# A change to a kernel

A Trainium2 kernel in raw Bass. Each change is traced through the code before it is run; then its result is given, and at the end why.

## The inputs

From the reference program:

~~~python
kernel_name = 'mk_perceiver_d1_seqx_r4_df94c9'
~~~

The reference program's inputs, by name, type and shape:

~~~text
x: float32 [1, 128, 256]
ctx_1024: float32 [1, 12544, 256]
L0_xattn_ln_l_w: float32 [256]
L0_xattn_ln_l_b: float32 [256]
L0_xattn_ln_c_w: float32 [256]
L0_xattn_ln_c_b: float32 [256]
L0_xattn_Wq: float32 [256, 1024]
L0_xattn_Wkv: float32 [256, 2048]
L0_xattn_Wo: float32 [1024, 256]
L0_xattn_bo: float32 [256]
L0_attn_Wq: float32 [256, 256]
L0_attn_bq: float32 [256]
L0_attn_Aq: float32 [8, 256]
L0_attn_Bq: float32 [256, 8]
L0_attn_Wk: float32 [256, 256]
L0_attn_bk: float32 [256]
L0_attn_Ak: float32 [8, 256]
L0_attn_Bk: float32 [256, 8]
L0_attn_Wv: float32 [256, 256]
L0_attn_bv: float32 [256]
L0_attn_Av: float32 [8, 256]
L0_attn_Bv: float32 [256, 8]
L0_attn_Wo: float32 [256, 256]
L0_attn_bo: float32 [256]
L0_attn_Ao: float32 [8, 256]
L0_attn_Bo: float32 [256, 8]
L0_ffn_weight: float8_e4m3fn [256, 256]
L0_ffn_weight_scale: float32 []
L0_ffn_bias: float32 [256]
~~~

## The kernel

This version passes the check below. Parts that the changes do not touch are left out, as marked.

~~~python
from contextlib import ExitStack
import numpy as np
import concourse.bass as bass
from concourse import mybir
ALU = mybir.AluOpType
ACT = mybir.ActivationFunctionType
AX_X = mybir.AxisListType.X
F32 = mybir.dt.float32
F32R = mybir.dt.float32r
BF16 = mybir.dt.bfloat16
U8 = mybir.dt.uint8
U16 = mybir.dt.uint16
I32 = mybir.dt.int32
FP16 = mybir.dt.float16
P = 128
EPS = 1e-5
FP8_MAX = 448.0
# ... lines 18 to 22 left out
):
    _, N, D = x.shape
    PAIRS = ctx.shape[0]
    H, DH = Wo.shape[1], Wo.shape[0]
    INNER = H * DH
    KD = D // P
    TILES = 2 * PAIRS
    S = TILES * P
    MI = INNER // P
    PASSES = 2
    HP = H // PASSES
    CH = 2
    HC = HP // CH
    CW = HC * P
    IH = INNER // PASSES
    ALL = PASSES * TILES
    SCALE = DH ** -0.5
    MH = MI // PASSES
    CM = MH // CH
    SLOTS = 4
    EXP_LO, EXP_HI = (float(np.float32(np.exp(np.float64(s)))) for s in (-11.0, 11.0))
    AH = 16
    AD = D // AH
    R = aAq.shape[0]
    HT = P // AD
    assert N == P and D == 2 * P and ctx.shape[1:] == (P, 2, D)
    with ExitStack() as stack:
        def sb(name, shape, dt=F32):
            return stack.enter_context(nc.sbuf_tensor(name, shape, dt))
        def sem(name):
            return stack.enter_context(nc.semaphore(name))
        wide = [stack.enter_context(nc.psum_tensor(f"wide{n}", [P, 2, 512], F32)) for n in range(4)]
        bank = [wide[n // 2][:, n % 2, :] for n in range(8)]
        acc = [bank[m][:, :].rearrange("p (a n q) -> p a n q", a=2, n=2) for m in range(MH)]
# ... lines 57 to 63 stand in the diff
        foldT = sb("foldT", [P, KD, D])
        lat = sb("lat", [P, D])
# ... lines 66 to 77 left out
        diff = [sb(f"diff{s}", [P, KD, 2 * P]) for s in range(2)]
        d_hi, d_lo = ([sb(f"{n}{s}", [P, KD, 2 * P], F32R) for s in range(2)] for n in ("d_hi", "d_lo"))
        ex = [sb(f"ex{b}", [P, HP, P]) for b in range(2)]
        ph = [sb(f"ph{b}", [P, HP, 2, P], F32R) for b in range(2)]
        vhl = [sb(f"vhl{b}", [P, HP, 2, DH], F32R) for b in range(2)]
# ... lines 83 to 93 stand in the diff
        f_sum = sb("f_sum", [P, D])
        identb = sb("identb", [P, P], BF16)
        ones_row = sb("ones_row", [1, P])
        neg_half, half_pow = sb("neg_half", [P, 2]), sb("half_pow", [P, 2])
        warm = sb("warm", [P, 1])
        head_mask = sb("head_mask", [P, HT])
        col_all = sb("col_all", [P, 6 * KD])
        lat_w, lat_b, ctx_w, ctx_b, abq_col, abk_col = (col_all[:, n * KD:(n + 1) * KD] for n in range(6))
        neg_w = sb("neg_w", [P, KD])
        stats = sb("stats", [P, 6])
        mv = sb("mv", [P, 2])
        veps = sb("veps", [P, 1])
        rstd = sb("rstd", [P, 1])
        c_stats = [sb(f"c_stats{b}", [P, 6]) for b in range(2)]
        c_mv = [sb(f"c_mv{s}", [P, 2, 2]) for s in range(2)]
        c_rstd = [sb(f"c_rstd{s}", [P, 2]) for s in range(SLOTS)]
        c_veps = [sb(f"c_veps{s}", [P, 2]) for s in range(2)]
# ... lines 111 to 139 stand in the diff
        s_x = sem("x_loaded")
        s_cols = sem("cols_loaded")
        s_wq = [sem(f"wq_half{n}_loaded") for n in range(PASSES)]
        s_wk = [sem(f"wk_half{n}_loaded") for n in range(PASSES)]
        s_wv = [sem(f"wv_half{n}_loaded") for n in range(PASSES)]
        s_wo = sem("wo_loaded")
        s_late = sem("late_weights_loaded")
        s_const = sem("pool_constants_ready")
        s_dstep = sem("dve_step_done")
        s_pstep = sem("pool_step_done")
        s_var = sem("variance_ready")
        s_rstd = sem("rstd_ready")
# ... lines 152 to 164 left out
        s_wvlo = sem("folded_wv_lo_ready")
# ... lines 166 to 180 left out
        s_vlo = sem("values_lo_ready")
        s_scores = sem("scores_ready")
        s_exp = sem("exp_ready")
        s_clip = sem("probs_clipped")
        s_phi = sem("probs_hi_ready")
        s_plo = sem("probs_lo_ready")
        s_den = sem("denominators_added")
# ... lines 188 to 213 stand in the diff
        s_apT2 = sem("self_probsT_bank_2_ready")
        s_apv = sem("self_outputs_computed")
        s_ao = sem("self_outputs_normalised")
# ... lines 217 to 225 stand in the diff
        s_ffn = sem("fp8_linear_computed")
        s_y = sem("y_ready")
        s_out = sem("out_stored")
        LATE = 16 * (1 + 4 * 3 + 2 + 3)
        def row(v):
            return v.rearrange("(a d) -> a d", a=1)
        def rows(w):
            return w.rearrange("(k p) n -> p k n", p=P)
        x_rows = x.rearrange("a n d -> (a n) d")
# ... lines 235 to 241 stand in the diff
            for p in range(PASSES):
                pair(p, 0, 0)
                with eng.Fori(1, 1 + LOOPED, UNROLL) as i:
                    for u in range(UNROLL):
                        pair(p, i + u, 1 + u)
                for i in range(1 + LOOPED, PAIRS):
                    pair(p, i, i)
        def half_1(t, k, a):
            return t[:, k, CH * CW:2 * CH * CW].rearrange("p (c a q) -> p c a q", c=CH, a=2)[:, :, a, :]
# ... lines 251 to 257 stand in the diff
            if isinstance(i, int) and i + ahead >= PAIRS:
# ... lines 259 to 264 left out
        def _(sp):
# ... lines 266 to 294 left out
            def late(dst, src):
# ... lines 296 to 304 stand in the diff
            def pair(p, i, phase):
                gp = p * PAIRS + i
                static = isinstance(i, int)
                ended = static and p == PASSES - 1
                if not (ended and i + 4 >= PAIRS):
                    over = static and i + 4 >= PAIRS
# ... lines 311 to 336 left out
        def _(pool):
# ... lines 338 to 371 left out
            def pair(p, i, phase):
# ... lines 373 to 378 left out
                if not (static and p == 0 and i == 0):
                    pool.wait_ge(s_exp, 2 * CH * gp)
                    pool.wait_ge(s_vlo, 2 * gp)
                if p == 0 and not over:
                    ctx_rstd(gp + 3, s3, s3_4, i + 3)
                else:
# ... lines 385 to 394 stand in the diff
            def mm3(dst, hi, lo, mhi, mlo, start, stop):
                pe.matmul(dst, hi, mhi, start=start, stop=False)
                pe.matmul(dst, hi, mlo, start=False, stop=False)
                return pe.matmul(dst, lo, mhi, start=False, stop=stop)
            def values(p, gp, s, b, first=False):
                g = 2 * gp + b
                if b == 0:
                    pe.wait_ge(s_dlo, gp + 1)
# ... lines 403 to 409 left out
            def scores(p, gp, s, b, c, first=False):
                g = 2 * gp + b
                if not first:
                    pe.wait_ge(s_exp, CH * (g - 1) + c + 1)
                cols = slice((p * CH + c) * CW, (p * CH + c + 1) * CW)
                keys = slice(b * P, (b + 1) * P)
                for k in range(KD):
# ... lines 417 to 434 stand in the diff
                        ins = pe.matmul(dst[:, n * D:(n + 1) * D], wkv[:, 0, half, k, m * P:(m + 1) * P], foldT[:, k, :],
# ... lines 436 to 497 left out
            def pair(p, i, phase):
                gp = p * PAIRS + i
                static = isinstance(i, int)
                for b in range(2):
                    next_p = p + 1 if static and i == PAIRS - 1 and b == 1 else p
                    first = static and i == 0 and b == 0
                    last = static and i == PAIRS - 1 and b == 1
                    ended = last and p == PASSES - 1
                    if next_p > p and not ended:
                        pe.wait_ge(s_wvlo, KD * PASSES)
                        pe.wait_ge(s_qklo, 2 * KD * CH)
                    if not ended:
# ... lines 510 to 516 stand in the diff
                            pe.wait_ge(s_wk[1], 16)
                        else:
                            pe.wait_ge(s_wkE, CH + extra)
# ... lines 520 to 528 left out
                    if p == 0 and extra in VALUE_STEPS:
                        n = extra - VALUE_STEPS[0]
                        if n:
                            pe.wait_ge(s_wvlo, KD + n)
                        else:
# ... lines 534 to 607 stand in the diff
                    ins = pe.transpose(bank[n][:, j * P:(j + 1) * P], a_p[:, 4 * n + j, :], ident[:, :])
                ins.then_inc(s_apTp, 1)
# ... lines 610 to 647 stand in the diff
                ins = pe.transpose(fq_bank[:, k * P:(k + 1) * P], f_q[:, k * P:(k + 1) * P], identb[:, :])
            ins.then_inc(s_fqTp, 1)
            pe.wait_ge(s_fqT, 1)
            pe.wait_ge(s_fwT, 1)
# ... lines 652 to 655 left out
        def _(act):
# ... lines 657 to 684 left out
            def exps(g, s4, b, c, used=True):
                act.wait_ge(s_scores, CH * g + c + 1)
                if used and c == 0:
                    act.wait_ge(s_den, g - 1)
                act.activation(ex[b][:, c * HC:(c + 1) * HC, :], sc_bank[c][:, :].rearrange("p (h q) -> p h q", h=HC),
                               ACT.Exp, scale=c_rstd[s4][:, b:b + 1]).then_inc(s_exp, 1)
            def p_high(g, b, used=True):
                act.wait_ge(s_clip, g + 1)
# ... lines 693 to 701 stand in the diff
            for k in range(KD):
                act.activation(latT[:, k, :], LAT_BANK[:, k * P:(k + 1) * P], ACT.Identity, bias=lat_b[:, k:k + 1],
                               scale=lat_w[:, k:k + 1]).then_inc(s_latT, 1)
# ... lines 705 to 723 left out
            def pair(p, i, phase):
                gp = p * PAIRS + i
                static = isinstance(i, int)
                ended = static and p == PASSES - 1
                begun = static and p == 0 and i == 0
                for b in range(2):
                    g = 2 * gp + b
                    more1 = not (ended and i == PAIRS - 1 and b == 1)
# ... lines 732 to 738 stand in the diff
                        v_high(g + 1, s4, 1 - b, used=not (begun and b == 0))
                        for c in range(CH):
                            exps(g + 1, s4, 1 - b, c, used=not (begun and b == 0))
                    if b == 0 and not (ended and i + 2 >= PAIRS):
                        s2 = slot(p, phase, 2, 2)
                        act.wait_ge(s_row[s2], (gp + (2 - s2)) * 16 + 32 * s2)
                        act.wait_ge(s_scores, 2 * CH * (gp + 1))
                        act.copy(d_hi[s2][:, :, :], diff[s2][:, :, :]).then_inc(s_dhi, 1)
# ... lines 747 to 760 left out
            def effective_weights(n):
                act.wait_ge(s_awp[n], 1)
# ... lines 763 to 795 stand in the diff
            act.dma_start(out_rows, y[:, :]).then_inc(s_out, 16)
        @block.vector
        def _(dve):
            count = [0]
            def link(ins):
                count[0] += 1
                ins.then_inc(s_dstep, 1)
                dve.wait_ge(s_dstep, count[0])
            nvar = [0]
            def normalise(dst, src):
                nvar[0] += 1
                link(dve.bn_stats(stats[:, :], src[:, :]))
                link(dve.bn_aggr(mv[:, :], stats[:, :]))
                dve.tensor_scalar(veps[:, :], mv[:, 1:2], EPS, None, ALU.add).then_inc(s_var, 1)
                dve.wait_ge(s_rstd, nvar[0])
                return dve.tensor_scalar(dst[:, :], src[:, :], mv[:, 0:1], rstd[:, 0:1], ALU.subtract, ALU.mult)
# ... lines 812 to 823 left out
            def v_low(g, s4, b):
                dve.wait_ge(s_vhi, g + 1)
                dve.scalar_tensor_tensor(vhl[b][:, :, 1, :], v_bank[:, :].rearrange("p (h d) -> p h d", h=HP),
                                         c_rstd[s4][:, b:b + 1], vhl[b][:, :, 0, :].bitcast(F32), ALU.mult, ALU.subtract)\
                   .then_inc(s_vlo, 1)
            def difference(s4, s):
                dve.tensor_tensor(diff[s][:, :, :], t_pair[s4][:, 0:KD, :],
                                  t_pair[s4][:, KD, :].unsqueeze(1).to_broadcast([P, KD, 2 * P]), ALU.subtract)\
                   .then_inc(s_diff, 1)
# ... lines 833 to 838 stand in the diff
                   .then_inc(s_plo, 1)
            def add_den(p, g, b, first):
                dve.wait_ge(s_clip, g + 1)
                if first:
                    dve.tensor_copy(den[p], ex[b][:, :, :]).then_inc(s_den, 1)
                else:
                    dve.wait_ge(s_den, g)
                    dve.tensor_tensor(den[p], den[p], ex[b][:, :, :], ALU.add).then_inc(s_den, 1)
# ... lines 847 to 903 left out
            def pair(p, i, phase):
# ... lines 905 to 910 left out
                for b in range(2):
# ... lines 912 to 916 left out
                    if b == 0 and not (ended and i + 3 >= PAIRS):
                        dve.wait_ge(s_tin[s3_4], landed(p, i, phase, 3, SLOTS))
                        dve.wait_ge(s_dlo, gp + 2)
                        difference(s3_4, s3)
                    if b == 1 and not (ended and i + 2 >= PAIRS):
# ... lines 922 to 939 stand in the diff
                        ctx_aggr(s3, 1)
                        ctx_veps(gp + 3, s3)
                    extra = step_of(p, i, b)
                    if p == 0 and extra in QK_STEPS:
                        n = extra - QK_STEPS[0]
                        dve.wait_ge(s_qkhi, KD * CH + n + 1)
                        dve.tensor_tensor(half_1(qk_lo, n // 2, n % 2), side_bank[:, :].rearrange("p (c q) -> p c q", c=CH),
                                          half_1(qk_hi, n // 2, n % 2).bitcast(F32), ALU.subtract).then_inc(s_qklo, 1)
# ... lines 948 to 1022 stand in the diff
            dve.tensor_tensor(f_q[:, :], f_sum[:, :], f_magic[:, :], ALU.subtract).then_inc(s_fq, 1)
# ... lines 1024 to 1028 left out
PRE = "L0_xattn_"
_OUTS = [((1, 128, 256), 'float32')]
def kernel(**inputs):
# ... lines 1032 to 1034 left out
    given = {name: np.asarray(v) for name, v in inputs.items()}
    D = given["x"].shape[-1]
    ctx = given["ctx_1024"]
    S = ctx.shape[1]
    INNER = given[PRE + "Wq"].shape[1]
    DH = 64
# ... lines 1041 to 1044 left out
    first = np.broadcast_to(ctx.reshape(S // (2 * P), 1, 1, 2 * P, D)[..., 0], (S // (2 * P), P, 1, 2 * P))
    vectors = [given[n] for n in (PRE + "ln_l_w", PRE + "ln_l_b", PRE + "ln_c_w", PRE + "ln_c_b",
                                  "L0_attn_bq", "L0_attn_bk")]
    laid = dict(
        x=given["x"], ctx=pairs, ctxT=np.concatenate([keys_T, first], axis=2),
        cols=np.concatenate([v.reshape(D // P, P).T for v in vectors], axis=1),
        Wq=halves(given[PRE + "Wq"]), Wk=halves(given[PRE + "Wkv"][:, 0:INNER]),
# ... lines 1052 to 1063 stand in the diff
        arrays[f"in_{name}_dram"] = a
        args[name] = nc.dram_tensor(f"in_{name}_dram", a.shape, mybir.dt.from_np(a.dtype), kind="ExternalInput").ap()
# ... lines 1066 to 1071 left out
~~~

## The check

Each version is built for the chip and then run in the instruction-level simulator with its race detector on. The run must end, and the outputs must be finite and agree with the reference within bounds. A version can fail by a data race, a semaphore race, a deadlock, NaN or inf, wrong values, a read of memory that it has not written, or a refusal by the build. The simulator fills memory that was never written with NaN and refuses most reads of bytes that still belong to an earlier tile. The race detector takes semaphore waits and drains, with what follows from them, as order. Queue order serves between TensorE's matmuls and transposes, except in the row-tile case below; on another engine it does not order a compute instruction's write after an earlier compute instruction's read, whatever the distance. It also counts as data races, when nothing orders them, two engines on one PSUM bank and 32-partition quadrant, reads included; two matmuls from different row tiles of one tiling mode into one bank and quadrant; and two Pool instructions in which different Q7 cores both read or both write the same 16 partitions, the cores being counted from each operand's start partition. A wait on an engine's compute instruction covers its earlier compute instructions. Most reads of SBUF or PSUM bytes last written under another tensor's name are refused, padding included.

## Change 1, to the kernel above

~~~diff
--- before.py
+++ after.py
@@ -57,7 +57,7 @@
         sc_bank, v_bank, side_bank = bank[4:6], bank[6], bank[7]
         KEY_BANK, Q_BANK, LAT_BANK = (bank[0], bank[1]), (bank[7], bank[5]), bank[4]
         QK_WIDE = ((wide[1], wide[0]), (wide[3], wide[1]))
-        DEN_BANK = (bank[4], bank[5])
+        WO_BANK = (bank[4], bank[5], v_bank, side_bank)
         align_pad = sb("align_pad", [P, 32])
         ident = sb("ident", [P, P])
         x_sb = sb("x_sb", [P, D])
@@ -83,11 +83,12 @@
         den_all = sb("den_all", [P, PASSES, HP, P])
         den = [den_all[:, p, :, :] for p in range(PASSES)]
         osum = [[sb(f"osum{p}{c}", [P, 2, CM, P]) for c in range(CH)] for p in range(PASSES)]
-        rden = [sb(f"rden{c}", [P, CW]) for c in range(CH)]
-        a_k1 = sb("a_k1", [P, P])
+        rden = [sb(f"rden{p}", [P, HP]) for p in range(PASSES)]
+        x1 = sb("x1", [P, D])
+        bo_all = sb("bo_all", [P, D])
+        par_mask = sb("par_mask", [P, 2])
         ones_sq = sb("ones_sq", [P, P])
         f_bytes = sb("f_bytes", [P, KD, D], U8)
-        f_w = sb("f_w", [P, KD, D], BF16)
         f_wT = sb("f_wT", [P, KD, D], BF16)
         aw = [sb(f"aw{n}", [P, KD, D]) for n in "qkvo"]
         f_b = sb("f_b", [P, D])
@@ -111,29 +112,30 @@
         rstd_all, sig_all = (sb(n, [P, TILES]) for n in ("rstd_all", "sig_all"))
         av = sb("av", [P, AH, AD + 1])
         a_max = sb("a_max", [P, AH])
+        a_bias = sb("a_bias", [P, AH])
         a_recip = sb("a_recip", [P, AH])
         amax = sb("amax", [P, 1])
+        f_top = sb("f_top", [P, 1])
         f_xs = sb("f_xs", [P, 1])
         f_inv = sb("f_inv", [P, 1])
         f_row_scale = sb("f_row_scale", [P, 1])
         f_ws = sb("f_ws", [P, 1])
         f_q = sb("f_q", [P, D], BF16)
         f_qT = sb("f_qT", [P, KD, P], BF16)
-        bo_row = sb("bo_row", [1, D])
         aa_all = sb("aa_all", [R, 4 * D])
         aa = [aa_all[:, n * D:(n + 1) * D] for n in range(4)]
         abT = [sb(f"abT{n}", [R, D]) for n in "qkvo"]
         abv_row, abo_row = sb("abv_row", [1, D]), sb("abo_row", [1, D])
         wo2 = wkv[:, :, :, :, :].rearrange("p a n k m -> p (a n k m)").rearrange("p (h d) -> p h d", h=H)
-        akT = den_all[:, :, :, :].rearrange("p n h q -> p (n h q)").rearrange("p (k h t) -> p k h t", k=KD, h=HT)
+        akT = den[0][:, 0:2 * KD, :].rearrange("p (k a) t -> p k a t", k=KD)
         a_p = wq[:, :, :, :].rearrange("p n k m -> p (n k m)").rearrange("p (h t) -> p h t", h=AH)
         t_flat = t_all[:, :, :, :].rearrange("p s k q -> p (s k q)")
         a_pT = t_flat[:, 0:AH * P].rearrange("p (h t) -> p h t", h=AH)
         t_rest = t_flat[:, AH * P:AH * P + 2 * KD * D].bitcast(U16).rearrange("p (n k d) -> p n k d", n=4, k=KD)
         f_u, f_mag, f_sgn, f_h = (t_rest[:, n, :, :] for n in range(4))
         awE = x_pair
-        x1, hn, x2, x2b = (ex[0][:, 2 * n:2 * n + 2, :].rearrange("p h q -> p (h q)") for n in range(4))
-        fn, fv, f_pow, f_magic = diff[0][:, 0, :], diff[0][:, 1, :], diff[1][:, 0, :], diff[1][:, 1, :]
+        hn, f_c, x2, x2b = (ex[0][:, 2 * n:2 * n + 2, :].rearrange("p h q -> p (h q)") for n in range(4))
+        fv, f_pow, f_magic = diff[0][:, 1, :], diff[1][:, 0, :], diff[1][:, 1, :]
         y = lat
         hT, aqT, aoT = latT, qT[:, 0:KD, :], qT[:, KD:2 * KD, :]
         ao = wkE[:, 0, :].rearrange("p (h d) -> p h d", h=AH)
@@ -188,26 +190,27 @@
         s_pv = sem("pv_done")
         s_part = sem("output_parts_copied")
         s_save = sem("outputs_saved")
-        s_denp = sem("denominators_on_all_partitions")
+        s_acc = sem("last_output_sums_done")
+        s_denp = sem("denominators_by_query")
         s_rden = sem("denominators_inverted")
-        s_osn = sem("outputs_normalised")
+        s_wop = sem("heads_projected")
+        s_x1 = sem("heads_added_to_x")
         s_lora = sem("loraA_scaled")
         s_awp = [sem(f"attn_weights_{n}_computed") for n in "qkvo"]
         s_awE = [sem(f"attn_weights_{n}_ready") for n in "qkvo"]
-        s_xattn = sem("cross_attention_computed")
         s_hn = sem("h_normalised")
         s_hTp = sem("h_transposed")
         s_hT = sem("hT_ready")
         s_akp = sem("self_k_computed")
         s_aqp = sem("self_q_computed")
-        s_ak1 = sem("self_kT_heads_8_15_with_bias")
         s_avp = sem("self_v_computed")
         s_aqT = sem("self_qT_ready")
-        s_akT = [sem(f"self_kT_half{m}_ready") for m in range(KD)]
+        s_akT = sem("self_kT_halves_ready")
         s_av = sem("self_v_ready")
         s_ascore = sem("self_scores_computed")
         s_amax = sem("self_max_ready")
         s_ashift = sem("self_scores_shifted")
+        s_abias = sem("self_max_negated_and_scaled")
         s_aexp = sem("self_exp_ready")
         s_apTp = sem("self_probs_transposed")
         s_apT = sem("self_probsT_banks_0_1_3_ready")
@@ -217,9 +220,7 @@
         s_aoTp = sem("self_outputs_transposed")
         s_aoT = sem("self_outputsT_ready")
         s_attn = sem("self_attention_computed")
-        s_fw = sem("fp8_weights_decoded")
-        s_fwTp = sem("fp8_weights_transposed")
-        s_fwT = sem("fp8_weightsT_ready")
+        s_fwT = sem("fp8_weights_decoded")
         s_fq = sem("fp8_rows_rounded")
         s_fqTp = sem("fp8_rows_transposed")
         s_fqT = sem("fp8_rowsT_ready")
@@ -235,7 +236,8 @@
         out_rows = out.rearrange("a n d -> (a n) d")
         CHUNK_M = [range(c * CM, (c + 1) * CM) for c in range(CH)]
         block = stack.enter_context(nc.Block())
-        AW_BANK = (0, 6, 3, 3)
+        AW_BANK = (3, 0, 3, 2)
+        PLAIN = (0, 2)
         UNROLL = 4
         LOOPED = 40
         def passes(eng, pair):
@@ -251,7 +253,9 @@
         def step_of(p, i, b):
             return 2 * (i - LOOPED - 1) + b if isinstance(i, int) and i > LOOPED else -1
         KEY_STEPS, QK_STEPS, VALUE_STEPS = range(0, 2), range(2, 6), range(6, 8)
-        DEN_STEPS, WO_STEPS = range(0, 2), range(4, 8)
+        DEN_STEP, WO_STEPS, LORA_STEP = 0, range(1, 1 + HP), 1 + HP
+        def place(m, a):
+            return m // CM * HC + a * CM + m % CM
         def slot(p, phase, ahead, n):
             return (p * PAIRS + phase + ahead) % n
         def stored(p, i, ahead):
@@ -296,9 +300,9 @@
                 sp.dma_start(dst, src, allow_slow_non_contiguous=True).then_inc(s_late, 16)
             scale_all = bass.AP(f_scale.tensor, 0, [[0, P], [1, 1]])
             bias_all = bass.AP(f_bias.tensor, 0, [[0, P], [1, D]])
-            late_loads = [(bo_row[:, :], row(bo))]
+            late_loads = [(bo_all[:, :], bass.AP(bo.tensor, 0, [[0, P], [1, D]]))]
             for n, (w, a, b_) in enumerate(((aWq, aAq, aBq), (aWk, aAk, aBk), (aWv, aAv, aBv), (aWo, aAo, aBo))):
-                late_loads += [(aw[n][:, :, :], rows(w)), (aa[n], a), (abT[n][:, :], b_.rearrange("d r -> r d"))]
+                late_loads += [(aw[n][:, :, :], rows(w)), (aa[n], a), (abT[n][:, :], b_)]
             late_loads += [(abv_row[:, :], row(abv)), (abo_row[:, :], row(abo)),
                            (f_bytes[:, :, :], rows(f_weight.bitcast(U8))), (f_ws[:, :], scale_all), (f_b[:, :], bias_all)]
             assert 16 * len(late_loads) == LATE
@@ -385,10 +389,6 @@
                     ctx_again(s3_4, i + 3 - PAIRS if over else i + 3)
             passes(pool, pair)
             inv_sqrt(2)
-            pool.wait_ge(s_ak1, 1)
-            pool.wait_ge(s_const, 5)
-            pool.tensor_tensor(akT[:, 1, :, :], a_k1[:, :].unsqueeze(1).to_broadcast([P, HT, P]),
-                               head_mask[:, :].unsqueeze(2).to_broadcast([P, HT, P]), ALU.mult).then_inc(s_akT[1], 1)
             inv_sqrt(3)
         @block.tensor
         def _(pe):
@@ -417,18 +417,32 @@
                     ins = mm3(sc_bank[c][:, :], d_hi[s][:, k, keys], d_lo[s][:, k, keys], qk_hi[:, k, cols],
                               qk_lo[:, k, cols], k == 0, k == KD - 1)
                 ins.then_inc(s_scores, 1)
-            def weighted_sum(gp, b, start, stop, saved=0):
+            def weighted_sum(gp, b, start, stop, saved=0, ended=False):
                 g = 2 * gp + b
-                pe.wait_ge(s_plo, g + 1)
+                if not ended:
+                    pe.wait_ge(s_plo, g + 1)
                 pe.wait_ge(s_vlo, g + 1)
                 for m in range(MH):
+                    if ended and m % CM == 0:
+                        pe.wait_ge(s_plo, g + 1 + m // CM)
                     if saved:
                         pe.wait_ge(s_save, saved - MH + m + 1)
                     for a in range(2):
-                        at = m // CM * HC + a * CM + m % CM
                         ins = pe.matmul(acc[m][:, a, :, :], vhl[b][:, 2 * m + a, :, :].rearrange("p n d -> p (n d)"),
-                                        ph[b][:, at, :, :], start=start and a == 0, stop=stop and a == 1)
-                ins.then_inc(s_pv, 1)
+                                        ph[b][:, place(m, a), :, :], start=start and a == 0, stop=stop and a == 1)
+                    if ended:
+                        ins.then_inc(s_acc, 1)
+                if not ended:
+                    ins.then_inc(s_pv, 1)
+            def denominators(dst, by_head, start, stop):
+                for h in range(HP):
+                    ins = pe.matmul(dst[:, h:h + 1], by_head[:, h, :], ones_sq[:, 0:1], start=start and h == 0,
+                                    stop=stop and h == HP - 1)
+                if stop:
+                    ins.then_inc(s_denp, 1)
+            def project(p, m, a, dst):
+                pe.matmul(dst, osum[p][m // CM][:, a, m % CM, :], wo2[:, p * HP + 2 * m + a, :], start=True, stop=True)\
+                  .then_inc(s_wop, 1)
             def key_fold(half, ms, dst):
                 for n, m in enumerate(ms):
                     for k in range(KD):
@@ -510,7 +524,12 @@
                         values(next_p, gp + b, slot(p, phase, b, 2), 1 - b)
                         for c in range(CH):
                             scores(next_p, gp + b, slot(p, phase, b, 2), 1 - b, c)
-                    weighted_sum(gp, b, first, last, saved=p * MH if first else 0)
+                    if ended:
+                        pe.wait_ge(s_den, ALL - 1)
+                        denominators(v_bank, den[1], True, False)
+                        pe.wait_ge(s_clip, ALL + 1)
+                        denominators(v_bank, ex[b], False, True)
+                    weighted_sum(gp, b, first, last, saved=p * MH if first else 0, ended=ended)
                     extra = step_of(p, i, b)
                     if p == 0 and extra in KEY_STEPS:
                         if extra == 0:
@@ -534,74 +553,71 @@
                             pe.wait_ge(s_wv[1], 16)
                             pe.wait_ge(s_qklo, 2 * KD * CH)
                         value_fold(1, n, side_bank)
-                    if p == 1 and extra in DEN_STEPS:
-                        denominators_0(extra)
+                    if p == 1 and extra == DEN_STEP:
+                        pe.wait_ge(s_const, 4)
+                        pe.wait_ge(s_wvlo, KD * PASSES)
+                        denominators(side_bank, den[0], True, True)
                     if p == 1 and extra in WO_STEPS:
-                        n = extra - WO_STEPS[0]
-                        if n == 0:
-                            pe.wait_ge(s_late, LATE)
+                        h = extra - WO_STEPS[0]
+                        if h == 0:
                             pe.wait_ge(s_wo, 32)
-                            pe.wait_ge(s_osn, CH)
-                            pe.matmul(side_bank[:, 0:D], ones_row[:, :], bo_row[:, :], start=True, stop=False)
-                        project(0, n // 2, range((n % 2) * 2, (n % 2) * 2 + 2))
-            def denominators_0(c):
-                if c == 0:
-                    pe.wait_ge(s_const, 4)
-                    pe.wait_ge(s_wvlo, KD * PASSES)
-                else:
-                    pe.wait_ge(s_rden, c)
-                pe.wait_ge(s_den, TILES)
-                pe.matmul(side_bank[:, :], ones_sq[:, :], den[0][:, c * HC:(c + 1) * HC, :], start=True, stop=True)\
-                  .then_inc(s_denp, 1)
-            def project(p, c, ats):
-                for at in ats:
-                    a, m = at // CM, c * CM + at % CM
-                    ins = pe.matmul(side_bank[:, 0:D], osum[p][c][:, a, m % CM, :], wo2[:, p * HP + 2 * m + a, :],
-                                    start=False, stop=(p == 1 and (c, at) == (CH - 1, HC - 1)))
+                            pe.wait_ge(s_save, MH)
+                            pe.wait_ge(s_rden, 1)
+                        elif h > 1:
+                            pe.wait_ge(s_x1, h)
+                        project(0, h // 2, h % 2, side_bank[:, h % 2 * D:(h % 2 + 1) * D])
+            passes(pe, pair)
+            def weights_plain(n):
+                pe.matmul(bank[AW_BANK[n]][:, :], ident[:, :], aw[n][:, :, :].rearrange("p k d -> p (k d)"),
+                          start=True, stop=False)
+            def weights_lora(n):
+                for k in range(KD):
+                    ins = pe.matmul(bank[AW_BANK[n]][:, k * D:(k + 1) * D], aa[n][:, k * P:(k + 1) * P], abT[n][:, :],
+                                    start=False, stop=(k == KD - 1))
+                ins.then_inc(s_awp[n], 1)
+            def busy(dst, n):
+                for _ in range(n):
+                    pe.matmul(dst[:, 0:P], ident[:, :], ident[:, :], start=True, stop=True)
+            def projected(n, m, dst):
+                for k in range(KD):
+                    ins = pe.matmul(dst, awE[n][:, k, m * P:(m + 1) * P], hT[:, k, :], start=(k == 0), stop=(k == KD - 1))
                 return ins
-            passes(pe, pair)
-            def effective_weights(n):
-                for k in range(KD):
-                    for m in range(KD):
-                        dst = bank[AW_BANK[n]][:, k * D + m * P:k * D + (m + 1) * P]
-                        pe.matmul(dst, aw[n][:, m, k * P:(k + 1) * P], ident[:, :], start=True, stop=False,
-                                  is_transpose=True)
-                        ins = pe.matmul(dst, aa[n][:, k * P:(k + 1) * P], abT[n][:, m * P:(m + 1) * P],
-                                        start=False, stop=True)
-                ins.then_inc(s_awp[n], 1)
-            pe.wait_ge(s_exp, CH * ALL)
-            pe.wait_ge(s_den, ALL)
-            for c in range(CH):
-                pe.matmul(DEN_BANK[c][:, :], ones_sq[:, :], den[1][:, c * HC:(c + 1) * HC, :], start=True, stop=True)\
-                  .then_inc(s_denp, 1)
+            for m in range(MH):
+                pe.wait_ge(s_save, PASSES * MH - MH + m + 1)
+                if m == 0:
+                    pe.wait_ge(s_rden, 2)
+                for a in range(2):
+                    project(1, m, a, WO_BANK[m][:, a * D:(a + 1) * D])
+            pe.wait_ge(s_late, LATE)
             pe.wait_ge(s_lora, 1)
-            effective_weights(1)
-            for c in range(CH):
-                pe.wait_ge(s_osn, CH + c + 1)
-                ins = project(1, c, range(HC))
-            ins.then_inc(s_xattn, 1)
-            effective_weights(0)
+            weights_plain(0)
+            weights_lora(0)
+            weights_plain(1)
             pe.wait_ge(s_hn, 1)
             for k in range(KD):
                 ins = pe.transpose(bank[1][:, k * P:(k + 1) * P], hn[:, k * P:(k + 1) * P], ident[:, :])
             ins.then_inc(s_hTp, 1)
+            weights_lora(1)
             pe.wait_ge(s_hT, 1)
-            for n, banks, done in ((1, (3, 1), s_akp), (0, (2, 2), s_aqp)):
-                pe.wait_ge(s_awE[n], 1)
-                for m in range(KD):
-                    for k in range(KD):
-                        ins = pe.matmul(bank[banks[m]][:, m * P:(m + 1) * P], awE[n][:, k, m * P:(m + 1) * P],
-                                        hT[:, k, :], start=(k == 0), stop=(k == KD - 1))
-                ins.then_inc(done, 1)
+            pe.wait_ge(s_awE[0], 1)
+            for m in range(KD):
+                projected(0, m, bank[1][:, (2 + m) * P:(3 + m) * P]).then_inc(s_aqp, 1)
+            pe.wait_ge(s_awE[1], 1)
+            for m in range(KD):
+                projected(1, m, bank[2][:, m * P:(m + 1) * P]).then_inc(s_akp, 1)
+            weights_plain(2)
             pe.wait_ge(s_aqT, 1)
-            for n in range(4):
-                m, half = n // 2, n % 2
-                if half == 0:
-                    pe.wait_ge(s_akT[m], 1)
-                pe.matmul(bank[4 + n][:, :], aqT[:, m, :],
-                          akT[:, m, 4 * half:4 * half + 4, :].rearrange("p h t -> p (h t)"),
-                          start=True, stop=True).then_inc(s_ascore, 1)
-            effective_weights(2)
+            for m in range(KD):
+                pe.wait_ge(s_akT, m + 1)
+                for r in range(4):
+                    rows_r = slice(32 * r, 32 * r + 32)
+                    ins = pe.matmul(bank[4 + r][:, 2 * m * P:2 * (m + 1) * P], aqT[rows_r, m, :],
+                                    akT[rows_r, m, :, :].rearrange("p a t -> p (a t)"), start=True, stop=True)
+                    if m == KD - 1:
+                        ins.then_inc(s_ascore, 1)
+            weights_lora(2)
+            weights_plain(3)
+            weights_lora(3)
             def transposed_probs(n):
                 pe.wait_ge(s_aexp, n + 1)
                 for j in range(4):
@@ -610,38 +626,34 @@
             transposed_probs(0)
             transposed_probs(1)
             pe.wait_ge(s_awE[2], 1)
-            pe.wait_ge(s_ashift, 2)
+            pe.wait_ge(s_aexp, 1)
             for k in range(KD):
-                pe.matmul(bank[5][:, 0:D], hT[:, k, :], awE[2][:, k, :], start=(k == 0), stop=False)
-            pe.matmul(bank[5][:, 0:D], ones_row[:, :], abv_row[:, :], start=False, stop=True).then_inc(s_avp, 1)
+                pe.matmul(bank[4][:, 0:D], hT[:, k, :], awE[2][:, k, :], start=(k == 0), stop=False)
+            pe.matmul(bank[4][:, 0:D], ones_row[:, :], abv_row[:, :], start=False, stop=True).then_inc(s_avp, 1)
+            pe.wait_ge(s_awE[3], 1)
             transposed_probs(2)
             transposed_probs(3)
             pe.wait_ge(s_av, 1)
-            for h in range(AH):
-                if h % 4 == 0:
-                    pe.wait_ge(*((s_apT, 1), (s_apT, 2), (s_apT2, 1), (s_apT, 3))[h // 4])
-                ins = pe.matmul(bank[4][:, h * (AD + 1):(h + 1) * (AD + 1)], a_pT[:, h, :], av[:, h, :],
+            for at in range(AH):
+                h = 8 * (at // 2 % 2) + 2 * (at // 4) + at % 2
+                if at % 4 == 0:
+                    pe.wait_ge(*((s_apT, 1), (s_apT, 2), (s_apT2, 1), (s_apT, 3))[at // 4])
+                ins = pe.matmul(bank[5][:, h * (AD + 1):(h + 1) * (AD + 1)], a_pT[:, at, :], av[:, h, :],
                                 start=True, stop=True)
             ins.then_inc(s_apv, 1)
-            effective_weights(3)
+            pe.matmul(bank[6][:, 0:D], ones_row[:, :], abo_row[:, :], start=True, stop=False)
+            busy(bank[7], 2)
             pe.wait_ge(s_ao, 1)
             for k in range(KD):
-                ins = pe.transpose(bank[5][:, k * P:(k + 1) * P],
+                ins = pe.transpose(bank[4][:, k * P:(k + 1) * P],
                                    ao[:, :, :].rearrange("p h d -> p (h d)")[:, k * P:(k + 1) * P], ident[:, :])
             ins.then_inc(s_aoTp, 1)
-            pe.matmul(bank[6][:, 0:D], ones_row[:, :], abo_row[:, :], start=True, stop=False)
+            busy(bank[7], 2)
             pe.wait_ge(s_aoT, 1)
-            pe.wait_ge(s_awE[3], 1)
             for k in range(KD):
                 ins = pe.matmul(bank[6][:, 0:D], aoT[:, k, :], awE[3][:, k, :], start=False, stop=(k == KD - 1))
             ins.then_inc(s_attn, 1)
-            pe.wait_ge(s_fw, 1)
-            fw_bank = bank[7][:, :].bitcast(BF16)
-            for m in range(KD):
-                for k in range(KD):
-                    ins = pe.transpose(fw_bank[:, k * D + m * P:k * D + (m + 1) * P], f_w[:, m, k * P:(k + 1) * P],
-                                       identb[:, :])
-            ins.then_inc(s_fwTp, 1)
+            busy(bank[7], 16)
             pe.wait_ge(s_fq, 1)
             fq_bank = bank[0][:, :].bitcast(BF16)
             for k in range(KD):
@@ -693,9 +705,18 @@
                 if used:
                     act.wait_ge(s_pv, g - 1)
                 act.copy(ph[b][:, :, 0, :], ex[b][:, :, :]).then_inc(s_phi, 1)
+            def p_high_last(g, b):
+                act.wait_ge(s_pv, g - 1)
+                for c in range(CH):
+                    act.wait_ge(s_clip, g + 1 + c)
+                    heads = slice(c * HC, (c + 1) * HC)
+                    act.copy(ph[b][:, heads, 0, :], ex[b][:, heads, :]).then_inc(s_phi, 1)
             def save_part(p):
-                act.wait_ge(s_pv, TILES * (p + 1))
+                if p == 0:
+                    act.wait_ge(s_pv, TILES)
                 for m in range(MH):
+                    if p > 0:
+                        act.wait_ge(s_acc, m + 1)
                     act.copy(osum[p][m // CM][:, :, m % CM, :], acc[m][:, :, 0, :]).then_inc(s_part, 1)
             act.wait_ge(s_cols, 16)
             act.wait_ge(s_latTp, 1)
@@ -732,7 +753,10 @@
                     s4 = slot(p, phase, b, SLOTS)
                     if static and p > 0 and i == 0 and b == 0:
                         save_part(p - 1)
-                    p_high(g, b, used=not begun)
+                    if more1:
+                        p_high(g, b, used=not begun)
+                    else:
+                        p_high_last(g, b)
                     if b == 1 and more1:
                         act.wait_ge(s_crstd, stored(p, i, 1))
                     if more1:
@@ -763,33 +787,35 @@
                 act.copy(awE[n][:, :, :], bank[AW_BANK[n]][:, :].rearrange("p (k d) -> p k d", k=KD))\
                    .then_inc(s_awE[n], 1)
             def self_exp(n):
-                act.wait_ge(s_ashift, n + 1)
-                act.activation(a_p[:, 4 * n:4 * n + 4, :], a_p[:, 4 * n:4 * n + 4, :], ACT.Exp,
-                               scale=AD ** -0.5).then_inc(s_aexp, 1)
+                heads = slice(4 * n, 4 * n + 4)
+                if n in PLAIN:
+                    act.wait_ge(s_abias, PLAIN.index(n) + 1)
+                    for j in range(4):
+                        at = 4 * n + j
+                        ins = act.activation(a_p[:, at, :], bank[4 + n][:, j * P:(j + 1) * P], ACT.Exp,
+                                             bias=a_bias[:, at:at + 1], scale=AD ** -0.5)
+                else:
+                    act.wait_ge(s_ashift, n // 2 + 1)
+                    ins = act.activation(a_p[:, heads, :], a_p[:, heads, :], ACT.Exp, scale=AD ** -0.5)
+                ins.then_inc(s_aexp, 1)
+            effective_weights(0)
             effective_weights(1)
-            effective_weights(0)
-            act.wait_ge(s_late, LATE)
-            act.wait_ge(s_akp, 1)
-            act.activation(a_k1[:, :], bank[1][:, P:2 * P], ACT.Identity, bias=abk_col[:, 1:2], scale=1.0)\
-               .then_inc(s_ak1, 1)
-            act.wait_ge(s_aqp, 1)
             for m in range(KD):
-                ins = act.activation(aqT[:, m, :], bank[2][:, m * P:(m + 1) * P], ACT.Identity,
+                act.wait_ge(s_aqp, m + 1)
+                ins = act.activation(aqT[:, m, :], bank[1][:, (2 + m) * P:(3 + m) * P], ACT.Identity,
                                      bias=abq_col[:, m:m + 1], scale=1.0)
             ins.then_inc(s_aqT, 1)
             self_exp(0)
+            effective_weights(2)
             self_exp(1)
-            effective_weights(2)
             self_exp(2)
+            effective_weights(3)
             self_exp(3)
             act.wait_ge(s_avp, 1)
             act.wait_ge(s_const, 6)
-            act.copy(av[:, :, 0:AD], bank[5][:, 0:D].rearrange("p (h d) -> p h d", h=AH)).then_inc(s_av, 1)
+            act.copy(av[:, :, 0:AD], bank[4][:, 0:D].rearrange("p (h d) -> p h d", h=AH)).then_inc(s_av, 1)
             act.wait_ge(s_apTp, 3)
             act.copy(a_pT[:, 8:12, :], bank[2][:, :].rearrange("p (h t) -> p h t", h=4)).then_inc(s_apT2, 1)
-            effective_weights(3)
-            act.wait_ge(s_fwTp, 1)
-            act.copy(f_wT[:, :, :], bank[7][:, 0:D].bitcast(BF16).rearrange("p (k d) -> p k d", k=KD)).then_inc(s_fwT, 1)
             act.wait_ge(s_fqTp, 1)
             act.copy(f_qT[:, :, :], bank[0][:, 0:P].bitcast(BF16).rearrange("p (k q) -> p k q", k=KD)).then_inc(s_fqT, 1)
             act.wait_ge(s_y, 1)
@@ -833,6 +859,18 @@
             def clip(g, b):
                 dve.wait_ge(s_exp, CH * g + CH)
                 dve.tensor_scalar(ex[b][:, :, :], ex[b][:, :, :], EXP_LO, EXP_HI, ALU.max, ALU.min).then_inc(s_clip, 1)
+            def clip_last(g, b):
+                for c in range(CH):
+                    heads = slice(c * HC, (c + 1) * HC)
+                    dve.wait_ge(s_exp, CH * g + c + 1)
+                    dve.tensor_scalar(ex[b][:, heads, :], ex[b][:, heads, :], EXP_LO, EXP_HI, ALU.max, ALU.min)\
+                       .then_inc(s_clip, 1)
+            def p_low_last(g, b):
+                for c in range(CH):
+                    heads = slice(c * HC, (c + 1) * HC)
+                    dve.wait_ge(s_phi, g + 1 + c)
+                    dve.tensor_tensor(ph[b][:, heads, 1, :], ex[b][:, heads, :], ph[b][:, heads, 0, :].bitcast(F32),
+                                      ALU.subtract).then_inc(s_plo, 1)
             def p_low(g, b):
                 dve.wait_ge(s_phi, g + 1)
                 dve.tensor_tensor(ph[b][:, :, 1, :], ex[b][:, :, :], ph[b][:, :, 0, :].bitcast(F32), ALU.subtract)\
@@ -922,18 +960,24 @@
                         d_low(gp + 2, slot(p, phase, 2, 2))
                     if b == 0 and new_stats:
                         ctx_stats(gp + 3, landed(p, i, phase, 3, SLOTS), s3_4, 0)
-                    p_low(g, b)
+                    if more1:
+                        p_low(g, b)
+                    else:
+                        p_low_last(g, b)
                     if b == 1 and more1:
                         dve.wait_ge(s_crstd, stored(p, i, 1))
                     if more1:
                         v_low(g + 1, s4, 1 - b)
-                    add_den(p, g, b, first=static and i == 0 and b == 0)
+                    if more1:
+                        add_den(p, g, b, first=static and i == 0 and b == 0)
                     if b == 0 and new_stats:
                         ctx_stats(gp + 3, landed(p, i, phase, 3, SLOTS), s3_4, 1)
                     if b == 0 and new_stats:
                         dve.wait_ge(s_cst, 2 * gp + 8)
                         dve.wait_ge(s_crstd, stored(p, i, 1))
-                    if more1:
+                    if ended and over and b == 0:
+                        clip_last(g + 1, 1 - b)
+                    elif more1:
                         clip(g + 1, 1 - b)
                     if b == 0 and new_stats:
                         ctx_aggr(s3, 0)
@@ -948,75 +992,91 @@
                     if p == 0 and extra in VALUE_STEPS:
                         n = extra - VALUE_STEPS[0]
                         wv_low(KD + n, 1, n, side_bank)
-                    if p == 1 and extra in DEN_STEPS:
-                        inverse(extra, side_bank)
-                        normalised(0, extra)
-                    if p == 1 and extra == DEN_STEPS[-1] + 1:
+                    if p == 1 and extra == DEN_STEP:
                         dve.wait_ge(s_late, LATE)
+                        dve.tensor_tensor(x1[:, :], x_sb[:, :], bo_all[:, :], ALU.add).then_inc(s_x1, 1)
+                        inverse(0, side_bank)
+                    if p == 1 and extra in WO_STEPS:
+                        h = extra - WO_STEPS[0]
+                        add_head(0, h // 2, h % 2, side_bank[:, h % 2 * D:(h % 2 + 1) * D])
+                    if p == 1 and extra == LORA_STEP:
                         dve.tensor_scalar(aa_all[:, :], aa_all[:, :], LORA_SCALE, None, ALU.mult).then_inc(s_lora, 1)
             def save(p):
                 for m in range(MH):
                     part = osum[p][m // CM][:, :, m % CM, :]
                     dve.wait_ge(s_part, MH * p + m + 1)
                     dve.tensor_tensor(part, part, acc[m][:, :, 1, :], ALU.add).then_inc(s_save, 1)
-            def inverse(n, src):
-                dve.wait_ge(s_denp, n + 1)
-                dve.reciprocal(rden[n % CH][:, :], src[:, :]).then_inc(s_rden, 1)
-            def normalised(p, c):
-                dve.wait_ge(s_rden, CH * p + c + 1)
-                dve.wait_ge(s_save, MH * p + CM * (c + 1))
-                flat = osum[p][c][:, :, :, :].rearrange("p a m q -> p (a m q)")
-                dve.tensor_tensor(flat, flat, rden[c][:, :], ALU.mult).then_inc(s_osn, 1)
+            def inverse(p, src):
+                dve.wait_ge(s_denp, p + 1)
+                dve.reciprocal(rden[p][:, :], src[:, 0:HP]).then_inc(s_rden, 1)
+            def add_head(p, m, a, src):
+                n, at = p * HP + 2 * m + a, place(m, a)
+                dve.wait_ge(s_rden, p + 1)
+                dve.wait_ge(s_wop, n + 1)
+                dve.wait_ge(s_x1, n + 1)
+                dve.scalar_tensor_tensor(x1[:, :], src, rden[p][:, at:at + 1], x1[:, :], ALU.mult, ALU.add)\
+                   .then_inc(s_x1, 1)
             passes(dve, pair)
-            for c in range(CH):
-                inverse(CH + c, DEN_BANK[c])
+            inverse(1, v_bank)
             save(PASSES - 1)
-            for c in range(CH):
-                normalised(PASSES - 1, c)
+            for m in range(MH):
+                for a in range(2):
+                    add_head(1, m, a, WO_BANK[m][:, a * D:(a + 1) * D])
             def fp8_weights():
                 link(dve.tensor_copy(f_u[:, :, :], f_bytes[:, :, :]))
                 dve.tensor_scalar(f_mag[:, :, :], f_u[:, :, :], 0x7F, 7, ALU.bitwise_and, ALU.logical_shift_left)
                 link(dve.tensor_scalar(f_sgn[:, :, :], f_u[:, :, :], 0x80, 8, ALU.bitwise_and, ALU.logical_shift_left))
                 link(dve.tensor_tensor(f_h[:, :, :], f_mag[:, :, :], f_sgn[:, :, :], ALU.bitwise_or))
-                dve.tensor_scalar(f_w[:, :, :], f_h[:, :, :].bitcast(FP16), 256.0, None, ALU.mult).then_inc(s_fw, 1)
+                dve.tensor_scalar(f_wT[:, :, :], f_h[:, :, :].bitcast(FP16), 256.0, None, ALU.mult).then_inc(s_fwT, 1)
             def per_head(t, n, w):
                 return t.unsqueeze(2).to_broadcast([P, n, w])
+            dve.wait_ge(s_x1, 1 + INNER // DH)
+            normalise(hn, x1).then_inc(s_hn, 1)
             dve.tensor_copy(identb[:, :], ident[:, :])
-            fp8_weights()
-            dve.wait_ge(s_xattn, 1)
-            link(dve.tensor_tensor(x1[:, :], x_sb[:, :], side_bank[:, 0:D], ALU.add))
-            normalise(hn, x1).then_inc(s_hn, 1)
             dve.wait_ge(s_hTp, 1)
             dve.tensor_copy(hT[:, :, :], bank[1][:, 0:D].rearrange("p (k q) -> p k q", k=KD)).then_inc(s_hT, 1)
             dve.wait_ge(s_const, 5)
-            dve.wait_ge(s_akp, 1)
-            dve.scalar_tensor_tensor(akT[:, 0, :, :], bank[3][:, 0:P].unsqueeze(1).to_broadcast([P, HT, P]),
-                                     abk_col[:, 0:1], per_head(head_mask[:, :], HT, P), ALU.add, ALU.mult)\
-               .then_inc(s_akT[0], 1)
+            link(dve.tensor_reduce(par_mask[:, :], head_mask[:, :].rearrange("p (j a) -> p a j", a=2), AX_X, ALU.add))
+            fp8_weights()
+            for m in range(KD):
+                dve.wait_ge(s_akp, m + 1)
+                dve.scalar_tensor_tensor(akT[:, m, :, :], bank[2][:, m * P:(m + 1) * P].unsqueeze(1).to_broadcast([P, 2, P]),
+                                         abk_col[:, m:m + 1], per_head(par_mask[:, :], 2, P), ALU.add, ALU.mult)\
+                   .then_inc(s_akT, 1)
             for n in range(4):
                 s_view = bank[4 + n][:, :].rearrange("p (h t) -> p h t", h=4)
                 dve.wait_ge(s_ascore, n + 1)
                 dve.tensor_reduce(a_max[:, 4 * n:4 * n + 4], s_view, AX_X, ALU.max).then_inc(s_amax, 1)
                 dve.wait_ge(s_amax, n + 1)
-                dve.tensor_tensor(a_p[:, 4 * n:4 * n + 4, :], s_view, per_head(a_max[:, 4 * n:4 * n + 4], 4, P),
-                                  ALU.subtract).then_inc(s_ashift, 1)
+                if n in PLAIN:
+                    dve.tensor_scalar(a_bias[:, 4 * n:4 * n + 4], a_max[:, 4 * n:4 * n + 4], -AD ** -0.5, None, ALU.mult)\
+                       .then_inc(s_abias, 1)
+                else:
+                    dve.tensor_tensor(a_p[:, 4 * n:4 * n + 4, :], s_view, per_head(a_max[:, 4 * n:4 * n + 4], 4, P),
+                                      ALU.subtract).then_inc(s_ashift, 1)
             for n in (0, 1, 3):
                 dve.wait_ge(s_apTp, n + 1)
                 dve.tensor_copy(a_pT[:, 4 * n:4 * n + 4, :], bank[n][:, :].rearrange("p (h t) -> p h t", h=4))\
                    .then_inc(s_apT, 1)
             dve.wait_ge(s_apv, 1)
-            o = bank[4][:, 0:AH * (AD + 1)].rearrange("p (h v) -> p h v", v=AD + 1)
+            o = bank[5][:, 0:AH * (AD + 1)].rearrange("p (h v) -> p h v", v=AD + 1)
             link(dve.reciprocal(a_recip[:, :].unsqueeze(2), o[:, :, AD:AD + 1]))
             dve.tensor_tensor(ao[:, :, :], o[:, :, 0:AD], per_head(a_recip[:, :], AH, AD), ALU.mult).then_inc(s_ao, 1)
             dve.wait_ge(s_aoTp, 1)
-            dve.tensor_copy(aoT[:, :, :], bank[5][:, 0:D].rearrange("p (k q) -> p k q", k=KD)).then_inc(s_aoT, 1)
+            dve.tensor_copy(aoT[:, :, :], bank[4][:, 0:D].rearrange("p (k q) -> p k q", k=KD)).then_inc(s_aoT, 1)
             dve.wait_ge(s_attn, 1)
             link(dve.tensor_tensor(x2[:, :], x1[:, :], bank[6][:, 0:D], ALU.add))
-            link(normalise(fn, x2))
-            link(dve.tensor_reduce(amax[:, :], fn[:, :], AX_X, ALU.max, apply_absolute_value=True))
-            link(dve.tensor_scalar(f_xs[:, :], amax[:, :], 1e-12, 1.0 / FP8_MAX, ALU.max, ALU.mult))
+            nvar[0] += 1
+            link(dve.bn_stats(stats[:, :], x2[:, :]))
+            link(dve.bn_aggr(mv[:, :], stats[:, :]))
+            dve.tensor_scalar(veps[:, :], mv[:, 1:2], EPS, None, ALU.add).then_inc(s_var, 1)
+            link(dve.tensor_scalar(f_c[:, :], x2[:, :], mv[:, 0:1], None, ALU.subtract))
+            link(dve.tensor_reduce(amax[:, :], f_c[:, :], AX_X, ALU.max, apply_absolute_value=True))
+            dve.wait_ge(s_rstd, nvar[0])
+            link(dve.tensor_scalar(f_top[:, :], amax[:, :], rstd[:, 0:1], 1e-12, ALU.mult, ALU.max))
+            link(dve.tensor_scalar(f_xs[:, :], f_top[:, :], 1.0 / FP8_MAX, None, ALU.mult))
             link(dve.reciprocal(f_inv[:, :], f_xs[:, :]))
-            link(dve.tensor_scalar(fv[:, :], fn[:, :], f_inv[:, 0:1], None, ALU.mult))
+            link(dve.tensor_scalar(fv[:, :], f_c[:, :], rstd[:, 0:1], f_inv[:, 0:1], ALU.mult, ALU.mult))
             link(dve.tensor_scalar(f_pow[:, :].bitcast(I32), fv[:, :].bitcast(I32), 0x7F800000, None, ALU.bitwise_and))
             link(dve.tensor_scalar(f_magic[:, :], f_pow[:, :], 2.0 ** -6, 1.5 * 2.0 ** 20, ALU.max, ALU.mult))
             link(dve.tensor_tensor(f_sum[:, :], fv[:, :], f_magic[:, :], ALU.add))
@@ -1052,12 +1112,12 @@
         Wv=halves(given[PRE + "Wkv"][:, INNER:2 * INNER]),
         Wo=given[PRE + "Wo"].reshape(INNER // DH, DH, D).transpose(1, 0, 2), bo=given[PRE + "bo"])
     for n in "qkvo":
-        laid["aW" + n] = given["L0_attn_W" + n]
+        laid["aW" + n] = given["L0_attn_W" + n].T
         if n in "vo":
             laid["ab" + n] = given["L0_attn_b" + n]
         laid["aA" + n] = given["L0_attn_A" + n]
-        laid["aB" + n] = given["L0_attn_B" + n]
-    laid.update(f_weight=given["L0_ffn_weight"], f_scale=given["L0_ffn_weight_scale"], f_bias=given["L0_ffn_bias"])
+        laid["aB" + n] = given["L0_attn_B" + n].T
+    laid.update(f_weight=given["L0_ffn_weight"].T, f_scale=given["L0_ffn_weight_scale"], f_bias=given["L0_ffn_bias"])
     arrays, args = {}, {}
     for name, v in laid.items():
         a = np.ascontiguousarray(v)
~~~

### Trace

1. Hunks in order.
- Bank tables: `DEN_BANK` becomes `WO_BANK` (banks 4, 5, 6, 7).
- SBUF: `rden` is [P, HP]. `x1`, `bo_all`, `par_mask`, `a_bias` and `f_top` are added; `a_k1`, `f_w` and `bo_row` are dropped. `akT` sits in `den[0]`; `hn` and `f_c` sit in `ex[0]`.
- Semaphores: `s_acc`, `s_wop`, `s_x1` and `s_abias` are new, `s_akT` is single, and `s_osn`, `s_xattn`, `s_ak1`, `s_fw` and `s_fwTp` go.
- Tables: `AW_BANK = (3, 0, 3, 2)`, `PLAIN`, steps, `place`. Loads: `bo_all` is broadcast, B is untransposed. Pool: the second `akT` half is removed.
- PE: `weighted_sum(ended)`, `denominators`, `project`, and a new tail with `weights_plain`, `weights_lora`, `projected`, and row-tiled self scores in banks 4 to 7.
- ACT: `p_high_last`, `save_part`, `self_exp` straight from PSUM for n in `PLAIN`. DVE: `clip_last`, `p_low_last`, `add_head`, new tail. Host: transposed weights.

2. Last cross-attention tile, g = ALL-1. Does a counter fall short? `clip_last` adds two increments after ALL-1 earlier ones, giving ALL+1, which matches `pe.wait_ge(s_clip, ALL + 1)` and `p_high_last`'s g+1 and g+2. `s_phi` and `s_plo` likewise end at ALL+1. `add_den` is skipped for that tile, so `s_den` ends at ALL-1, which is what PE awaits. The `over` condition is in left-out lines. The counts agree.

3. Does `denominators(v_bank, ...)` overwrite values that `v_low(g)` still reads? DVE issues `v_low(g)` before `add_den(g-1)`, and the latter supplies `s_den` = ALL-1. A wait on an engine's compute instruction covers its earlier compute instructions, so `pe.wait_ge(s_den, ALL - 1)` closes it.
`start` is set only at h = 0 of the first call. The Trainium skill, in "PSUM — Partial Sum Buffer", says such a matmul clears the bits of the whole bank and later ones overwrite where the bit is clear. The eight columns then accumulate the second call correctly.

4. In-loop heads, p = 1. `project(0, h // 2, h % 2, side_bank[...])` puts odd and even heads in halves of bank 7. Does PE write head 1 while DVE reads head 0? `h > 1` waits only for head h-2. But the next step's `weighted_sum` waits on `s_plo`, from the next `p_low`, which DVE issues after `add_head` of head 0. That wait covers the read before head 1 is projected, and the same holds for head 7 after head 6. Ordered.
The steps need `extra` up to 9, that is i = 45; `PAIRS` = `ctx.shape[0]` is 12544 / 256 = 49, so i = 45 is reached.

5. Tail heads, p = 1. PE runs
`for a in range(2): project(1, m, a, WO_BANK[m][:, a * D:(a + 1) * D])`
with no wait between a = 0 and a = 1. For m = 0 both halves are in bank 4, and `s_wop` goes to 9 and then 10. DVE's `add_head(1, 0, 0)` has n = 8 and waits `s_wop` at 9, then reads bank 4 columns 0:256. What orders that read against the matmul that brings 10, into bank 4 columns 256:512? `s_rden` and `s_x1` are DVE's own increments. `save` runs before the read, but PE is the one that reads its `s_save`, and its own waits for `s_part` lead back through ACT's waits for `s_acc` to PE's weighted sums alone; it tells DVE nothing of the second matmul. The middle trip m = 2 (counts 13, 14, bank 6) and the last m = 3 (15, 16, bank 7) have the same form. Nothing closes this. The check counts two engines on one bank and quadrant as a race even at disjoint columns, and both operands span all 128 partitions.

6. Is it perhaps hidden by time, since DVE must first finish `save`? Timing may separate m = 0, yet at m = 3 PE waits for the last save (`s_save` 8). In either case the order is not established by any semaphore, and the detector uses semaphore waits and drains.

7. Self-attention Q. PE: `projected(0, m, bank[1][:, (2 + m) * P:(3 + m) * P]).then_inc(s_aqp, 1)` for m = 0, 1, with no wait between. ACT: `act.wait_ge(s_aqp, m + 1)`, then reads `bank[1][:, (2 + m) * P:(3 + m) * P]`. At m = 0 ACT starts at count 1 and reads columns 256:384 while PE streams the two k matmuls into 384:512 of bank 1. PE waits on nothing of ACT's in between. This overlap is likely in time too. The old code kept one increment after both halves, so reading began only when the bank was quiet.

8. Self-attention K repeats it. `projected(1, m, bank[2][:, m * P:(m + 1) * P]).then_inc(s_akp, 1)` against DVE's `dve.wait_ge(s_akp, m + 1)` and its read of `bank[2][:, m * P:...]`. At m = 0 DVE may read while PE writes m = 1. DVE's earlier `fp8_weights()` may delay it but does not order it.

9. Self scores. Row slice r writes only bank 4+r, so different row tiles never share a bank. Increments come at m = 1 only, after both writes. Head order: the slot is at = 4r+2m+a and the head is 8m+2r+a; at = 6 gives `8*(3%2)+2*1+0` = 10, matching r = 1, m = 1, a = 0. `par_mask` sums `head_mask` over j by parity, and `link` waits before it is read.

10. Bank reuse. `weights_plain(2)` into bank 3 follows the `s_awE[0]` wait. `weights_plain(3)` into bank 2 follows `s_akT` 2. `transposed_probs(2)` into bank 2 follows `s_awE[3]`. V into bank 4 follows `s_aexp` 1. These are closed. The ACT exp on banks 4 and 6 follows DVE's max through `s_abias`.

11. Remaining values. `aW` arrives transposed, so an identity matmul plus lora gives W transposed, matching the old transposed result. `f_wT` is decoded directly from the transposed bytes. `akT` reuses `den[0]` under its own tensor, whose PE reads ended before `s_denp` 1, which DVE awaited in `inverse(0, ...)`. No wait in the printed tail lacks its increments, so no deadlock from a missing increment shows.

12. Weighing: the bank conflicts of steps 5, 7 and 8 are unordered on every schedule. The one in the tail heads comes first in program order, and the Q projection is the likeliest to overlap physically. "PSUM — Partial Sum Buffer" in the Trainium skill confirms that a TensorE write against a ScalarE or VectorE read collides at disjoint columns of one bank. The forecast is a data race report, before any value comparison.

Verdict before the run: it fails with a data race (chance of passing: 10 in 100).

### Result

The version failed with a data race.

~~~text
PsumBankConflict: PSUM bank conflict (core 0): DVE READ(wide2) and the earlier PE WRITE(wide2) both use PSUM bank 4, partitions 0-31, and nothing orders them: the earlier instruction is PE instruction #5216 and engine DVE is only synchronized with PE instructions through #5215.
Prior Instruction I-2722 :  PE Matmult out=[dt.float32@wide2_set+256:[[1024, 128], [1, 256]]] in=[dt.float32@wkv_set+2304:[[4096, 128], [1, 256]], dt.float32@osum10_set+256:[[512, 128], [1, 128]]] start_tensor_calc=True stop_tensor_calc=True tile_size=(128, 128) tile_position=(0, 0)  update:S[heads_projected]++1
Current Instruction I-4940 : DVE TensorScalarPtr wait:S[heads_added_to_x]>=9 out=[dt.float32@x1_set:[[256, 128], [1, 256]]] in=[dt.float32@wide2_set:[[1024, 128], [1, 256]], dt.float32@rden1_set:[[8, 128], [1, 1]], dt.float32@x1_set:[[256, 128], [1, 256]]] op0=AluOpType.mult reverse0=False op1=AluOpType.add reverse1=False apply_transpose=False is_tensor_scalar_addr=False is_scalar_tensor_tensor=True is_tensor_tensor_scan=False negate_second_output=False  update:S[heads_added_to_x]++1
~~~

## Trying a fix

Step 5 found it: PE #5216 is the second half-bank matmul (`wide2` +256, bank 4), while DVE is synchronized only through #5215, the first half. Steps 7 and 8 name the same slip at `s_aqp` (bank 1) and `s_akp` (bank 2), so all three waits are mended.

~~~diff
--- before.py
+++ after.py
@@ -802,5 +802,5 @@
             effective_weights(1)
             for m in range(KD):
-                act.wait_ge(s_aqp, m + 1)
+                act.wait_ge(s_aqp, KD)
                 ins = act.activation(aqT[:, m, :], bank[1][:, (2 + m) * P:(3 + m) * P], ACT.Identity,
                                      bias=abq_col[:, m:m + 1], scale=1.0)
@@ -1013,5 +1013,5 @@
                 n, at = p * HP + 2 * m + a, place(m, a)
                 dve.wait_ge(s_rden, p + 1)
-                dve.wait_ge(s_wop, n + 1)
+                dve.wait_ge(s_wop, n + 1 if p == 0 else n + 2 - a)
                 dve.wait_ge(s_x1, n + 1)
                 dve.scalar_tensor_tensor(x1[:, :], src, rden[p][:, at:at + 1], x1[:, :], ALU.mult, ALU.add)\
@@ -1040,5 +1040,5 @@
             fp8_weights()
             for m in range(KD):
-                dve.wait_ge(s_akp, m + 1)
+                dve.wait_ge(s_akp, KD)
                 dve.scalar_tensor_tensor(akT[:, m, :, :], bank[2][:, m * P:(m + 1) * P].unsqueeze(1).to_broadcast([P, 2, P]),
                                          abk_col[:, m:m + 1], per_head(par_mask[:, :], 2, P), ALU.add, ALU.mult)\
~~~

For p = 1 both heads of a bank now wait for 10, 12, 14 or 16, the last being all that PE gives. In-loop heads keep n + 1, since head 1 is projected only a step later and a pair wait would deadlock. PE issues both Q and both K halves without needing their readers, so waiting for KD adds no cycle. The remaining risk is a later fault that the first report hid, above all in the new self-attention tail. Chance of passing: 80 in 100.

The patched version passed the check.

The pass confirms that the patched version, with all three waits raised, has no race that the check sees; it was not run on a chip. It does not prove the Q and K hunks separately, since no run tested either alone. The patch cures the fault: each first reader now follows the last write of its pair. It gives up reading one half while the other is written, and that overlap was itself the hazard. The rest of the change stays.

## Why change 1 failed

The change puts two heads in each tail bank and raises `s_wop` after each, while `add_head` waits only for its own head. The check counts a PE write and a DVE or ACT read in one bank and quadrant as a race, even at disjoint columns, when nothing orders the two. The Trainium skill's "PSUM — Partial Sum Buffer" says that on hardware such accesses collide when they fall together. Before the change, `s_xattn`, `s_akp` and `s_aqp` each rose once, after the last matmul of their group. On a chip the harm needs a real overlap: unlikely for the blamed pair, since DVE still has saves to do, but likely for Q.

The trace in hindsight. The forecast of a data race was right. Step 5 decided it, and step 6 rightly held that elapsed time is not order. Steps 7 and 8 named the same form in bank 1 (Q) and bank 2 (K); the message does not reach them, and the patched version closes them together with the tail heads, so no run shows either by itself. Step 2 left the `over` condition to unprinted lines. The first run stopped on another pair; the patched version then ran to its end with right values, so that condition does not harm this check.

To carry over. When one PSUM bank and quadrant receives several matmuls, check every write there against every DVE or ACT read, whatever the columns. Either the read waits for the write, as in the patched tail, or the write is ordered after the read, as with the in-loop heads of step 4.
